# A change to a kernel

A Trainium2 kernel in raw Bass. Each change is traced through the code before it is run; then its result is given, and at the end why.

## The inputs

From the reference program:

~~~python
kernel_name = 'mk_conv_seq_d4_conv_nchw192_85d34d'
~~~

The reference program's inputs, by name, type and shape:

~~~text
x: float32 [4, 192, 56, 56]
L0_conv_bn_gamma: float32 [192]
L0_conv_bn_beta: float32 [192]
L0_conv_qkv_w: float32 [576, 192]
L0_conv_qkv_b: float32 [576]
L0_conv_dm_w: float32 [49, 64, 7, 7]
L0_conv_dm_b: float32 [49]
L0_conv_rel_bias: float32 [49, 6]
L0_conv_proj_w: float32 [192, 192]
L0_conv_proj_b: float32 [192]
L0_conv_c1_w: float32 [768, 192]
L0_conv_c1_b: float32 [768]
L0_conv_c2_w: float32 [192, 768]
L0_conv_c2_b: float32 [192]
L1_conv_wg1: float32 [32, 192]
L1_conv_bn2_g: float32 [32]
L1_conv_bn2_b: float32 [32]
L1_conv_bn2_m: float32 [32]
L1_conv_bn2_v: float32 [32]
L1_conv_wg2: float32 [32, 32]
L1_conv_bg2: float32 [32]
L1_conv_beta: float32 [1]
L1_conv_w1d: float32 [192, 192, 3]
L1_conv_b1d: float32 [192]
L1_conv_bn1_g: float32 [192]
L1_conv_bn1_b: float32 [192]
L1_conv_bn1_m: float32 [192]
L1_conv_bn1_v: float32 [192]
L2_conv_n1g: float32 [192]
L2_conv_n1b: float32 [192]
L2_conv_qkv_w: float32 [576, 192]
L2_conv_qkv_b: float32 [576]
L2_conv_temp: float32 [6, 1, 1]
L2_conv_rpb: float32 [225, 6]
L2_conv_proj_w: float32 [192, 192]
L2_conv_proj_b: float32 [192]
L2_conv_hft_w: float32 [192, 1, 3, 3]
L2_conv_hft_b: float32 [192]
L2_conv_n2g: float32 [192]
L2_conv_n2b: float32 [192]
L2_conv_fc1_w: float32 [768, 192]
L2_conv_fc1_b: float32 [768]
L2_conv_sgn_g: float32 [384]
L2_conv_sgn_b: float32 [384]
L2_conv_sg_w: float32 [384, 1, 3, 3]
L2_conv_sg_b: float32 [384]
L2_conv_fc2_w: float32 [192, 384]
L2_conv_fc2_b: float32 [192]
L3_conv_ln_w: float32 [192]
L3_conv_ln_b: float32 [192]
L3_conv_in_proj_w: float32 [384, 192]
L3_conv_conv_w: float32 [192, 1, 3, 3]
L3_conv_conv_b: float32 [192]
L3_conv_x_proj_w: float32 [4, 20, 192]
L3_conv_dt_proj_w: float32 [4, 192, 12]
L3_conv_dt_proj_b: float32 [4, 192]
L3_conv_A_log: float32 [4, 192, 4]
L3_conv_Ds: float32 [4, 192]
L3_conv_out_norm_w: float32 [192]
L3_conv_out_norm_b: float32 [192]
L3_conv_out_proj_w: float32 [192, 192]
~~~

## The kernel

This version passes the check below. Parts that the changes do not touch are left out, as marked.

~~~python
from contextlib import ExitStack
import numpy as np
import concourse.bass as bass
from concourse import mybir
ACT = mybir.ActivationFunctionType
ALU = mybir.AluOpType
AX = mybir.AxisListType
F32 = mybir.dt.float32
F32R = mybir.dt.float32r
BF16 = mybir.dt.bfloat16
NI, C, HW, W = 4, 192, 3136, 56
EPS = 1e-5
# ... lines 13 to 18 left out
class Prog:
# ... lines 20 to 38 left out
    def ve(self, fn, *waits):
        return self.op("vector", fn, *waits)
    def ac(self, fn, *waits):
        return self.op("scalar", fn, *waits)
    def po(self, fn, *waits):
# ... lines 44 to 147 left out
def at(t, p0, np_, off, *dims):
    if isinstance(t, Bank):
        return Spot(t, p0, np_, off, dims)
    if isinstance(t, tuple):
        t, off = t[0], t[1] + off
    width = 1
    for n in t.shape[1:]:
        width *= n
    return bass.AP(t, p0 * width + off, [[width, np_]] + [list(d) for d in dims])
# ... lines 157 to 177 left out
def tt(out, a, b, op):
    return Act(lambda e: e.tensor_tensor(real(out), real(a), real(b), op), 68 + 1.04 * size(out), pool=100 + 2.2 * size(out))
# ... lines 180 to 202 left out
class Ring:
    def __init__(self, psum, first):
        self.psum, self.first, self.holder = psum, first, [None] * len(first)
    def take(self):
        return Bank(self)
# ... lines 208 to 230 left out
        self.bank, self.p0, self.n, self.off, self.ap = bank, p0, n, off, [(0, n)] + [tuple(x) for x in dims]
# ... lines 232 to 245 left out
    t1 = p.dma(p.sem("n_ld1"), Z[:, :, :], d["c_z"])
    t2 = p.dma(p.sem("n_ld2"), ROW[:, :], d["c_row"], eng="gpsimd")
# ... lines 248 to 267 left out
class Norm:
# ... lines 269 to 287 left out
    def spread(self, kind, waits):
        p = self.p
        bank = self.spreads.take()
# ... lines 291 to 294 left out
    def parts(self, src, copy, *waits):
        (H, R), p = self.rows, self.p
        t1 = copy(H[:, :], src, *waits)
        return t1, p.ve(stt(R[:, :], src, self.k["Z"][:, 3, 0:1], H[:, :].bitcast(F32), ALU.mult, ALU.subtract), t1, self.rows_read)
    def __call__(self, tiles, centre, scale, ready, free=()):
        p = self.p
        p.strand = self.name
        mean = self.stats.take()
        t = self.sums(mean, tiles, range(len(tiles)), (*ready, mean, *self.k["in"]))
        t1, t2 = self.parts(mean[:, 0:224], lambda o, i, *w: p.ac(act(o, i, ACT.Copy), *w), t, self.parted)
        mean.give(t1, t2)
        variance = self.stats.take()
# ... lines 307 to 337 left out
def gated(p, X, gate, waits):
    p.strand, done = "gated", {}
    for j in range(7):
        for m in range(3):
            x = at(X, 0, 128, HW * m + 448 * j, (1, 448))
            done[j] = p.po(ts(x, x, gate[:, m:m + 1], 0.0, ALU.mult, ALU.add), *waits[j])
    return done
def first_norm(p, norms, k, X, x_ready, XN, xn_free, chunks):
    done = {}
    def norm(j):
        xn = lambda m: at(XN, 0, 128, m * HW + 448 * j, (1, 448))
        def centre(m, bank, t):
            return p.ve(tt(xn(m), at(X, 0, 128, m * HW + 448 * j, (1, 448)), bank[:, 0:448], ALU.subtract), t), xn(m)
# ... lines 351 to 356 left out
class Weights:
# ... lines 358 to 361 left out
    def make(self, w, *waits):
# ... lines 363 to 365 left out
        p.ve(tt(L[:, 0, :], w[:, 0, :], H[:, 0, :].bitcast(F32), ALU.subtract), t)
        for img in range(2):
            half = slice(64 * img, 64 * img + 64)
            self.ready = p.ve(tt(L[half, 1, :], w[half, 1 + img, :], H[half, 1, :].bitcast(F32), ALU.subtract))
        return self.ready
    def products(self, out, cols, img, x):
        (H, L, S), half = x, slice(64 * img, 64 * img + 64)
# ... lines 373 to 375 left out
class Parts:
# ... lines 377 to 380 left out
    def make(self, src, *waits, high=None, low=None):
        p = self.p
        high, low = high or p.ac, low or p.po
        k = self.n % len(self.slots)
        self.n += 1
        H, L, S = self.slots[k]
# ... lines 387 to 394 left out
        for img in range(2):
            t2 = low(tt(L[:, img, :], src(img), H[:, img, :].bitcast(F32), ALU.subtract), t, *read)
        for img in range(2):
            t3 = p.ve(tt(S[64 - 64 * img:128 - 64 * img, img, :], half(x, img), S[64 * img:64 * img + 64, img, :].bitcast(F32), ALU.subtract), t)
        return k, self.slots[k], (t, t2, t3)
MIX = ["0", "1", "2", "3", "4", "5", "6", "02", "46", "12", "35", "34", "56", "012", "3456"]
def layer0_qkv(p, ctx, outer, cm, d, PS, q_dram, v_dram):
# ... lines 402 to 437 left out
    for i in range(2):
        zero = p.po(ms(at(QS[i], 0, 128, 0, (29, 96), (28, 2)), 0.0))
# ... lines 440 to 446 left out
    bank = ring.take()
    t_av = p.pe([mm(bank[:, 0:2], swap[:, :], der[:, 4:6])], t_ag, swap_in, bank)
    t1 = p.ve(cp(der[:, 2:4], bank[:, 0:2]), t_av)
    bank.give(t1)
    t2 = p.ve(tt(der[:, 6:7], der[:, 4:5], der[:, 2:3], ALU.subtract), t1)
# ... lines 452 to 463 left out
    bank = ring.take()
# ... lines 465 to 472 left out
    t1 = p.ve(stt(der[:, 12:15], par[:, 4:7], par[:, 10:11], bank[:, 0:3], ALU.mult, ALU.add), t_b)
# ... lines 474 to 478 left out
    def parts(names, rows, wait):
        for name, r in zip(names, rows):
            t = p.ve(cp(DMH[:, MIX.index(name), :], dm(r)), wait)
            t = p.ve(tt(DML[:, MIX.index(name), :], dm(r), DMH[:, MIX.index(name), :].bitcast(F32), ALU.subtract), t)
        return t
    add = lambda o, a, b, *waits: p.po(tt(dm(o), dm(a), dm(b), ALU.add), *waits)
    t = parts(["0", "1", "2", "3", "4", "5", "6"], range(7), dm_in)
    t1 = add(8, 4, 6, add(7, 0, 2, dm_in))
    t1 = add(1, 1, 2, t, t1)
    t1 = add(2, 3, 5, t1)
    t1 = add(5, 5, 6, add(3, 3, 4, t1))
    t = parts(["02", "46", "12", "35", "34", "56"], [7, 8, 1, 2, 3, 5], t1)
    t1 = add(4, 3, 5, add(0, 0, 1, t))
# ... lines 492 to 495 left out
    for n in range(14):
        b, j = divmod(n, 7)
        k = n % 2
        x = lambda m: X[:, b, m * HW + 448 * j:m * HW + 448 * j + 448]
        p.strand = "norm"
        for m in range(3):
            c = 2 * (m == 2)
            tn = p.ve(ts(x(m), x(m), der[:, c:c + 1], der[:, 8 + c // 2:9 + c // 2], ALU.subtract, ALU.mult), x_in[b, m, 1], t_sc)
        kx, parts_x, tx = xs.make(x, tn)
        p.strand = "qk"
        for g in range(3):
            for img in range(2):
                bank = ring.take()
                free = stored_q[k]
                t = p.pe(W.products(bank[:, 0:448], slice(128 * g, 128 * g + 128), img, parts_x), t_w, *tx, bank, free)
                xs.read[kx] += (t,)
                for hd in range(2):
                    for lo in (0, 64):
                        out = at(QS[k], lo, 64, (6 * img + 2 * g + hd) * 232 + (lo == 0), (29, 8), (1, 28))
                        src = at(bank, 64 * hd, 64, int(lo == 0), (56, 8), (2, 28))
                        bias = der[64 * hd:64 * hd + 64, 12 + g:13 + g]
                        if hd:
                            t1 = p.ac(act(out, src, ACT.Identity, bias=bias), t, zero, t_bias, free)
                        else:
                            t2 = p.ve(ts(out, src, bias, None, ALU.add), t, zero, t_bias, free)
                bank.give(t1, t2)
        p.strand = "store"
        for img in range(2):
            stored_q[k] = p.dma(sem_q[k], q_dram[2 * b + img].rearrange("h p n -> p h n")[:, :, 232 * j:232 * j + 232], QS[k][:, img, :, :], t1, t2)
        p.strand = "v"
        for m in range(3):
            bank = ring.take()
            free = stored_v[k]
            if m < 2:
                fns = W.products(bank[:, 0:448], slice(384, 512), m, parts_x)
            else:
                fns = [mm(bank[64 * i:64 * i + 64, 0:448], wq[:, (0, 1 + i)[part], 512:576], x((i, 2)[part]), part == 0, part == 1)
                       for part in range(2) for i in range(2)]
            t = p.pe(fns, tn, *tx, t_w, bank, free)
            t1 = p.ac(act(VS[k][:, m, :], bank[:, 0:448], ACT.Identity, bias=der[:, 15 + (m == 2):16 + (m == 2)]), t, t_bias, free)
            bank.give(t1)
        xs.read[kx] += (t,)
        p.strand = "store"
        for dr, (r, m) in pair_rows(v_dram, b, j):
            stored_v[k] = p.dma(sem_v[k], dr, VS[k][r, m, :], t1)
        stored[b] = (*stored_q, *stored_v)
        if n == 8:
            b_in = [p.dma(sem_b[i], B[:, i, 87:59 * 29], q_dram[i, 0], t_mix, *stored[0]) for i in range(2)]
    p.strand = ""
    return DMH, DML, t_mix, stored, (B, z_b, sem_b, b_in)
def layer0_attention(p, ctx, cm, d, PS, mix, q_dram, v_dram, stored, qk, o_dram):
    nc, ident = p.nc, cm["ident"]
    WH, WL, t_mix = mix
    sb = lambda n, s, dt=F32: ctx.enter_context(nc.sbuf_tensor("la_" + n, s, dt))
    LG = sb("lg", [98, 32, 98])
    SP, TMP = [sb(f"sp{i}", [98, 2, 8, 28]) for i in range(2)], [sb(f"tmp{i}", [98, 392]) for i in range(2)]
    P0, P1, Q1, D1, D3 = (sb(n, [98, 392]) for n in ("p0", "p1", "q1", "d1", "d3"))
    Q0 = sb("q0", [98, 2, 8, 28])
    OS = [sb(f"os{i}", [128, 448]) for i in range(2)]
    ES = [sb(f"es{i}", [98, 8, 49]) for i in range(2)]
    EB = [sb(f"eb{i}", [98, 4 * 266]) for i in range(2)]
    stat = sb("stat", [98, 2, 3, 8])
    par, lb = sb("par", [128, 32]), sb("lb", [98, 18])
    BB, z_b, sem_b, first_in = qk
    B = [BB[:, i, :] for i in range(2)]
    SUM = {n: sb("s" + n, [128, 464]) for n in ("02", "13", "01", "23", "0123")}
    XQ = [[sb(f"x{n}{i}", [128, 16, 31], F32R) for n in "hl"] for i in range(3)]
    VT = sb("vt", [112, 56, 128])
    A = sb("a", [128, 112 * 98])
    VP, VS = lambda n, off, *dims: at(A, 0, n, off, *dims), 7 * 868
    conv_banks, t_banks, x_banks, w_banks = (Ring(PS, r) for r in ((0, 1, 2), (3, 4), (5, 6), (7,)))
    sem_v, sem_o, sem_p = p.sem("la_v"), [p.sem(f"la_o{i}") for i in range(2)], p.sem("la_p")
    units = [(b, h) for b in range(2) for h in range(6)]
    images = [(u, i) for u in range(12) for i in range(2)]
    p.strand = "start"
    par_in = p.dma(sem_p, par[:, :], d["l0_par"])
    t_lb = p.ve(ts(lb[:, 0:6], par[0:98, 13:19], par[0:98, 12:13], None, ALU.add), par_in)
    p.ve(ts(lb[:, 6:12], lb[:, 0:6], 2.0, None, ALU.mult), t_lb)
    t_lb = p.ve(ts(lb[:, 12:18], lb[:, 0:6], -4.0, None, ALU.mult), t_lb)
    z_x = [p.po(ms(at(t, 0, 128, 0, (31, 16), (30, 2)).bitcast(F32), 0.0)) for pair in XQ for t in pair][-1]
    z_e = [p.po(ms(t[:, :], 0.0)) for t in EB][-1]
    b_in, b_read = dict(enumerate(first_in)), [()] * 2
    x_read, sum_read = [z_b, None, None], {n: () for n in SUM}
# ... lines 579 to 585 stand in the diff
        u, i = images[n]
        b, h = units[u]
        b_in[n] = p.dma(sem_b[n % 2], B[n % 2][:, 87:59 * 29], q_dram[2 * b + i, h], *b_read[n % 2], *stored[b])
    def mix_rows(n):
        nonlocal mixed
        quarter = lambda r: at(BB, 0, 128, 64 * 29 * (n % 2) + 29 * r, (116, 16), (1, 29))
        whole = lambda n: at(SUM[n], 0, 128, 0, (29, 16), (1, 29))
        sums = {"02": (quarter(0), quarter(2)), "13": (quarter(1), quarter(3)), "01": (quarter(0), quarter(1)),
                "23": (quarter(2), quarter(3)), "0123": (whole("01"), whole("23"))}
        made = {}
        for name in ("0", "2", "02", "1", "3", "13", "01", "23", "0123"):
            p.strand = "mix"
            if len(name) == 1:
                src, t = quarter(int(name)), b_in[n]
            else:
                x, y = sums[name]
                src = whole(name)
                t = made[name] = p.po(tt(src, x, y, ALU.add), b_in[n], *sum_read[name], *([made["23"]] if name == "0123" else []))
            k = mixed % 3
            mixed += 1
            hi, lo = (at(q, 0, 128, 1, (31, 16), (1, 29)) for q in XQ[k])
            t1 = p.ac(act(hi, src, ACT.Copy), t, x_read[k], z_x)
            t2 = p.po(tt(lo, src, hi.bitcast(F32), ALU.subtract), t1, x_read[k])
            if len(name) > 1:
                sum_read[name] = (t1, t2)
            if name == "0123":
                sum_read["01"], sum_read["23"] = (*sum_read["01"], t), (*sum_read["23"], t)
            if name == "23":
                b_read[n % 2] = (t1, t2)
            yield XQ[k], (t1, t2), k
    def convolve(n):
        nonlocal d_read, q_read
        u, img = images[n]
        b, h = units[u]
        parts = mix_rows(n)
        bias, bias2, bias4 = (lb[:, 6 * i + h:6 * i + h + 1] for i in range(3))
        def product(rows, in_order):
            q, tx, k = next(parts)
            p.strand = "conv"
            bank = conv_banks.take()
            dims, cols = (((31, 15), (1, 28)), 420) if in_order else (((31, 2), (62, 7), (1, 28)), 392)
            terms = [(w, x, i, row, c) for w, x in ((WH, q[0]), (WL, q[0]), (WH, q[1])) for i, row in enumerate(rows) for c in range(4)]
            fns = [mm(bank[0:98, 0:cols], w[:, MIX.index(row), 98 * c:98 * c + 98], at(x, 0, 128, 31 * i + c, *dims), f == 0, f + 1 == len(terms))
                   for f, (w, x, i, row, c) in enumerate(terms)]
            for f in range(0, len(fns), 12):
                t = p.pe(fns[f:f + 12], *tx, t_mix, bank)
            x_read[k] = t
            return bank, t
        flat = lambda t: t[:, :]
        halves = lambda t: at(t, 0, 98, 0, (196, 2), (1, 196))
        in_bank = lambda t, s: at(t, 0, 98, 28 * s, (28, 2), (56, 7), (1, 28))
        rows_of = lambda t, s: at(t, 0, 98, 224, (-196, 2), (1, 196)) if s else at(t, 0, 98, 0, (224, 2), (1, 196))
        out = lambda r: at(LG, 0, 98, 392 * r + 49 * img, (1568, 2), (98, 4), (1, 49))
        by_pair = lambda t: at(t, 0, 98, 0, (196, 2), (1, 4), (4, 49))
        k = n % 2
        def first(rows, s, b=None):
            bank, t = product(rows, True)
            for e, c in ((0, 8), (1, 7)):
                o, i = at(SP[s], 0, 98, 224 * e, (28, c), (1, 28)), at(bank, 0, 98, 28 * e, (56, c), (1, 28))
                waits = (t, t_lb, sp_read[s])
                t1 = p.ac(act(o, i, ACT.Copy) if b is None else act(o, i, ACT.Identity, bias=b), *waits)
            bank.give(t1)
            return t1
        ta = first(("2", "6"), 0)
        bank, t = product(("0", "4"), False)
        t1 = p.ve(tt(halves(TMP[0]), halves(bank), rows_of(SP[0], 0), ALU.add), t, ta, tmp_read[0])
        tp1 = sp_read[0] = p.ve(stt(halves(P1), halves(bank), bias, rows_of(SP[0], 1), ALU.add, ALU.add), t, ta, t_lb, *d_read)
        bank.give(tp1)
        bank, t = product(("02", "46"), False)
        tp0 = tmp_read[0] = p.ve(stt(flat(P0), bank[0:98, 0:392], bias, flat(TMP[0]), ALU.add, ALU.subtract), t, t1)
        bank.give(tp0)
        ta = first(("1", "5"), 1)
        bank, t = product(("3",), True)
        for e, c in ((0, 8), (1, 7)):
            tq0 = p.ve(tt(Q0[:, e, 0:c, :], at(bank, 0, 98, 28 * e, (56, c), (1, 28)), SP[1][:, e, 0:c, :], ALU.add), t, ta, *q_read)
        t1 = sp_read[1] = p.ve(tt(at(TMP[1], 0, 98, 0, (196, 2), (28, 7), (1, 28)), in_bank(bank, 1), SP[1][:, :, 0:7, :], ALU.add), t, ta, tmp_read[1])
        bank.give(t1)
        bank, t = product(("1", "35"), False)
        tq1 = tmp_read[1] = p.ve(tt(flat(Q1), bank[0:98, 0:392], flat(TMP[1]), ALU.subtract), t, t1, *q_read)
        bank.give(tq1)
        p.strand = "join"
        j1 = p.po(tt(flat(D1), flat(P0), flat(Q1), ALU.add), tp0, tq1, *d_read)
        j3 = p.po(tt(halves(D3), halves(P1), rows_of(Q0, 1), ALU.add), tp1, tq0)
        o0 = p.po(tt(out(0), by_pair(P0), at(Q0, 0, 98, 0, (224, 2), (1, 4), (4, 49)), ALU.add), lg_read)
        o2 = p.po(tt(out(2), by_pair(P1), by_pair(Q1), ALU.add), lg_read)
        ta = first(("12", "56"), 0, bias2)
        p.strand = "join"
        j1 = p.po(tt(halves(D1), halves(D1), rows_of(SP[0], 0), ALU.add), j1, ta)
        j3 = sp_read[0] = p.po(tt(halves(D3), rows_of(SP[0], 1), halves(D3), ALU.subtract), j3, ta)
        bank, t = product(("0", "34"), False)
        t1 = p.ve(stt(flat(TMP[0]), bank[0:98, 0:392], bias4, flat(D1), ALU.add, ALU.add), t, j1, tmp_read[0])
        o3 = p.ve(tt(out(3), by_pair(bank), by_pair(D3), ALU.add), t, j3, lg_read)
        bank.give(o3)
        bank, t = product(("012", "3456"), False)
        o1 = tmp_read[0] = p.ve(tt(out(1), by_pair(bank), by_pair(TMP[0]), ALU.subtract), t, t1, lg_read)
        bank.give(o1)
        d_read, q_read = (o1, o2), (o2,)
        lg_done[n] = (o1, o2)
    def softmax(u, py):
        nonlocal lg_read
        p.strand = f"softmax{py % 2}"
        bank = t_banks.take()
        t = lg_read = p.pe([tr(bank[0:98, 98 * j:98 * j + 98], LG[:, 4 * py + j, :], ident[0:98, 0:98]) for j in range(4)],
                           *lg_done[2 * u], *lg_done[2 * u + 1], bank)
        b = py % 2
        lg, es = at(bank, 0, 98, 0, (49, 8), (1, 49)), at(ES[b], 0, 98, 0, (49, 8), (1, 49))
# ... lines 692 to 706 stand in the diff
            bank = x_banks.take()
            n = 84 if c else 112
            e_read[q] = t = p.pe([tr(bank[0:n, 98 * j:98 * j + 98], at(EB[q], 0, 98, 266 * j + 14 * (7 + 8 * c - py), (1, n)),
                                     ident[0:98, 0:98]) for j in range(4)], put, bank, a_read, vp_read[u - u % 2])
            dst = at(A, 0, n, ((64 + 8 * (py - 2) if c else 8 * py) + 4 * q) * 98, (1, 392))
            if q == 0:
                t1 = p.ve(cp(dst, bank[0:n, 0:392]), t)
            else:
                t1 = p.ac(act(dst, bank[0:n, 0:392], ACT.Copy), t)
            a_done[q] = t1
            bank.give(t1)
        p.strand = f"softmax{py % 2}"
    def windows(u):
        nonlocal vt_read
        b, h = units[u]
        p.strand = "windows"
        free, done = (a_read, *stored[1]), [None, None]
        for i in range(2):
            v_in = p.dma(sem_v, at(A, 64 * i, 64, VS, (1, HW)), v_dram[2 * b + i][32 * h:32 * h + 64], *free)
        z = None
        for o, dims in ((0, ((868, 7), (1, 42))), (59 * 14, ((868, 7), (1, 42))), (42, ((14, 56), (1, 3))), (6 * 868 + 53, ((14, 56), (1, 3)))):
            z = p.po(ms(VP(128, o, *dims), 0.0), z, *free)
        for n, cols, src, dst in ((7, 8, 0, 3), (6, 3, 8, 11), (6, 3, 5, 868)):
            t = p.ac(act(VP(128, 42 + dst, (868, n), (14, 56), (1, cols)), VP(128, VS + src, (8, n), (56, 56), (1, cols)), ACT.Copy), v_in, *free)
        for g in range(14):
            bank = x_banks.take()
            wins = range(4 * g, 4 * g + 4)
            part = [(w, 112 if w < 49 else 84) for w in wins]
            tw = p.pe([tr(bank[0:m, 128 * i:128 * i + 128], VP(128, w % 7 * 868 + w // 7 * 112, (1, m)), ident[:, :]) for i, (w, m) in enumerate(part)],
                      t, z, bank, vt_read)
            for m in sorted({m for _, m in part}):
                js = [i for i, (_, k) in enumerate(part) if k == m]
                src = at(bank, 0, m, 128 * js[0], (1, 128 * len(js)))
                dst = at(VT, 0, m, 128 * wins[js[0]], (1, 128 * len(js)))
                if g % 2:
                    tg = p.ve(cp(dst, src), tw)
                else:
                    tg = p.ac(act(dst, src, ACT.Copy), tw)
            bank.give(tg)
            done[g % 2] = tg
        vp_read[u], vt_done[u] = tw, done
    def apply(u):
        nonlocal a_read, vt_read
        b, h = units[u]
# ... lines 751 to 757 stand in the diff
                for c in range(2):
                    for g, (i, ty) in enumerate(four):
                        n, lo = (112, 84)[c], 16 * c
                        fns.append(mm(bank[32 * g:32 * g + 32, 64 * tx + lo:64 * tx + 64],
                                      at(VT, 0, n, 128 * ((ty + c) * 7 + tx) + 64 * i + 32 * (h % 2), (1, 32)),
                                      at(A, 0, n, 64 * c * 98 + 49 * i + 7 * ty + tx, (98, 64 - lo)), c == 0, c == 1))
            t = p.pe(fns, *vt_done[u - u % 2], a_done[0], a_done[1], bank, os_stored[r % 2])
            o, n = OS[r % 2], 32 * len(four)
            t1 = p.ac(act(at(o, 0, n, 0, (56, 8), (8, 7), (1, 8)), at(bank, 0, n, 0, (8, 8), (64, 7), (1, 8)), ACT.Copy), t, os_stored[r % 2])
            bank.give(t1)
            for g, (i, ty) in enumerate(four):
                os_stored[r % 2] = p.dma(sem_o[r % 2], o_dram[2 * b + i, 32 * h:32 * h + 32, 448 * ty:448 * ty + 448], o[32 * g:32 * g + 32, :], t1)
        a_read = vt_read = t
    for u in range(12):
        if u % 2 == 0:
            windows(u)
        for n in (2 * u, 2 * u + 1):
            convolve(n)
            if n + 2 < 24:
                load(n + 2)
        for py in range(8):
            softmax(u, py)
        apply(u)
    p.strand = ""
    return os_stored
def layer0_mlp(p, ctx, cm, d, PS, o_dram, o_stored, x0_dram, gate, X):
    nc, ident = p.nc, cm["ident"]
    sb = lambda n, s, dt=F32: ctx.enter_context(nc.sbuf_tensor("m_" + n, s, dt))
    p.strand = "start"
    NS = 4
    wp, w2 = sb("wp", [128, 3, 192]), sb("w2", [128, 6, 64])
    XS, OI = [sb(f"x{i}", [128, 3, 448]) for i in range(NS)], [sb(f"o{i}", [128, 3, 448]) for i in range(3)]
    W1, WP = Weights(p, ctx, "m_w1", 768), Weights(p, ctx, "m_wp", 192)
    W2H, W2L = sb("w2h", [128, 6, 128], F32R), sb("w2l", [128, 6, 128], F32R)
    xs, os_ = Parts(p, ctx, "m_px", 2), Parts(p, ctx, "m_po", 1)
    H, HH, HL = sb("h", [128, 12, 448]), sb("hh", [128, 12, 448], F32R), sb("hl", [128, 12, 448], F32R)
    w1 = at(H, 0, 128, 0, (768, 3), (1, 768))
    w2r = at(H, 0, 128, 2304, (128, 6), (1, 128))
    wg = sb("wg", [128, 3, 32])
    wd = sb("wd", [128, 3, 192])
    wg2 = sb("wg2", [128, 64])
    par = sb("par", [128, 40])
    con = sb("con", [128, 256])
    G = sb("g", [128, 448])
    gsum = sb("gsum", [64, 2, 7])
    XP = sb("xp", [128, 2, 3, 49])
    FI = sb("fi", [128, 2, 49])
    sm = sb("sm", [128, 160])
    out_banks, p_banks, h_banks, g_banks = (Ring(PS, range(*r)) for r in ((0, 3), (3, 4), (4, 7), (7, 8)))
    sem_w = [p.sem(f"m_w{i}") for i in range(9)]
    sem_x, sem_i = [p.sem(f"m_x{i}") for i in range(NS)], [p.sem(f"m_i{i}") for i in range(3)]
    sem_s = [p.sem(f"m_s{i}") for i in range(NS)]
    PB, C1B, C2B, BN2, BG2, BETA, BN1, B1D, CHID, EPSC = 0, 2, 8, 10, 14, 15, 16, 24, 26, 28
    x_read, o_read, x_stored = [()] * NS, [()] * 3, [None] * NS
    loaded_x, loaded_o = {}, {}
    xd = d["x"].rearrange("b c h w -> b c (h w)")
    def chunk(n, m, r=slice(0, 128)):
        return at(X, r.start, r.stop - r.start, HW * m + 448 * n, (1, 448)) if n < 7 else XS[n % NS][r, m, :]
    def load(n):
        p.strand = "load"
        b, j = divmod(n, 7)
        s, so = n % NS, n % 3
        for dr, (r, m) in pair_rows(o_dram, b, j):
            loaded_o[n] = p.dma(sem_i[so], OI[so][r, m, :], dr, *o_read[so], *o_stored)
        for dr, (r, m) in pair_rows(xd, b, j):
            loaded_x[n] = p.dma(sem_x[s], chunk(n, m, r), dr, *(() if b == 0 else (*x_read[s], x_stored[s])))
    wp_in = p.dma(sem_w[0], wp[:, :, :], d["m_wp"])
    load(0)
    p.strand = "start"
    w1_in = p.dma(sem_w[2], w1, d["m_w1"])
    par_in = p.dma(sem_w[1], par[:, 0:32], d["m_par"])
    w2_in = (p.dma(sem_w[3], w2r, d["m_w2"][:, :, 0:128]), p.dma(sem_w[8], w2[:, :, :], d["m_w2"][:, :, 128:192]))
    load(1)
    p.strand = "start"
    wg_in = p.dma(sem_w[4], wg[:, :, :], d["m_wg"])
    con_in = p.dma(sem_w[5], con[:, :], d["m_con"])
    wd_in = p.dma(sem_w[6], wd[:, :, :], d["m_wd"])
    wg2_in = p.dma(sem_w[7], wg2[:, :], d["m_wg2"])
    load(2)
    p.strand = "start"
# ... lines 838 to 840 left out
    t_w2 = p.ve(tt(W2L[:, :, :], w2r, W2H[:, :, :].bitcast(F32), ALU.subtract), t)
    A2, S2, A1, S1 = 32, 33, 34, 36
    t1 = p.ac(act(sm[:, 0:1], par[:, BN2 + 3:BN2 + 4], ACT.Sqrt, bias=par[:, EPSC:EPSC + 1]), par_in)
    t1 = p.ac(act(sm[:, 1:3], par[:, BN1 + 6:BN1 + 8], ACT.Sqrt, bias=par[:, EPSC:EPSC + 1]))
    t2 = p.ve(rcp(sm[:, 4:7], sm[:, 0:3]), t1)
# ... lines 846 to 849 left out
    p.ve(tt(par[:, S2:S2 + 1], par[:, BN2 + 1:BN2 + 2], sm[:, 8:9], ALU.subtract), t4)
    t_bn = p.ve(tt(par[:, S1:S1 + 2], par[:, BN1 + 2:BN1 + 4], sm[:, 9:11], ALU.subtract))
    x1_done, h_done, h_read = {}, {}, [(t_w2,)] * 12
    def proj(n):
# ... lines 854 to 857 left out
        for m in (2, 0, 1):
            bank = p_banks.take()
# ... lines 860 to 869 left out
    def c1(n):
# ... lines 871 to 873 left out
        for i in range(12):
            p.strand = "c1"
            m, img = divmod(i, 2)
            bank = h_banks.take()
# ... lines 878 to 882 left out
            t3 = p.po(tt(HL[:, i, :], H[:, i, :], HH[:, i, :].bitcast(F32), ALU.subtract), t2, *h_read[i])
            h_done[n, i] = (t1, t2, t3)
        xs.read[k] += (t,)
    def c2(n):
        p.strand = "c2"
        s = n % NS
        out = {m: out_banks.take() for m in (0, 1, 2)}
# ... lines 890 to 902 left out
    def stats(n, x0_done):
# ... lines 904 to 909 left out
        bank = g_banks.take()
# ... lines 911 to 915 left out
        t1 = p.ac(act(G[0:64, :], bank[0:64, 0:448], ACT.Relu, bias=par[0:64, S2:S2 + 1], scale=par[0:64, A2:A2 + 1],
                      accum_out=gsum[:, b, j:j + 1]), t, t_bn)
# ... lines 918 to 926 left out
    def gates(b, t_sum, t_g):
        p.strand = "stats"
        bank = g_banks.take()
        GM, XG, XQ, PM, SI, MK, IDX, YS, Y2 = 0, 1, 2, 3, 4, 5, 80, 84, 88
        t1 = p.ve(red(sm[0:64, GM:GM + 1], gsum[:, b, :], ALU.add), t_g)
        t2 = p.pe([mm(bank[0:64, 0:1], wg2[0:64, :], sm[0:64, GM:GM + 1])], t1, wg2_in, bank)
        if b == 0:
# ... lines 934 to 938 left out
            t8 = p.ve(ts(sm[0:32, PM:PM + 1], sm[0:32, PM:PM + 1], 12582912.0, 12582912.0, ALU.add, ALU.subtract), t7)
# ... lines 940 to 964 left out
        t2 = p.ve(red(sm[:, YS:YS + 3], at(G, 0, 128, 0, (49, 3), (1, 49)), ALU.add), t1)
# ... lines 966 to 999 left out
def window_attention(p, ctx, cm, k3, d, XN, xn_done, PS, b):
# ... lines 1001 to 1030 left out
    for t, n in [(QW[i], 1920) for i in range(2)] + [(VW[i], 1920) for i in range(2)] + \
                [(KX[i], 5952) for i in range(2)] + [(VB[i], 768) for i in range(2)] + [(OC, 372), (SC, 124)]:
        z = p.po(ms(at(t, 0, 128, 0, (1, n)), 0.0))
    t_zero = z
    bank = ring.take()
# ... lines 1036 to 1045 left out
    t1 = p.ve(tt(der[:, 0:6], par[:, QB:QB + 6], bank[:, 0:6], ALU.add), t_b)
# ... lines 1047 to 1059 left out
    e_read, et_read, vb_read = [(), ()], [None, None], [None, None]
# ... lines 1061 to 1065 left out
    def qkv(w, t, m):
# ... lines 1067 to 1069 left out
        bank = ring.take()
# ... lines 1071 to 1094 left out
    def carry(w):
# ... lines 1096 to 1098 left out
        for T, n, ln, lo, dst in ((KX, 12, 496, 372, 0), (QW, 30, 64, 48, 0), (VW, 30, 64, 48, 0)):
            sz = 124 if T is KX else 16
            pool_done = p.po(ts(at(T[b], 0, 128, 0, (ln, n), (1, sz)), at(T[a], 0, 128, lo, (ln, n), (1, sz)),
                                1.0, 0.0, ALU.mult, ALU.add), pool_done, *ready[w], *buf_read[b])
            if w == 8:
                l = 310 if T is KX else 40
                pool_done = p.po(ms(at(T[b], 0, 128, l, (ln, n), (1, ln - l)), 0.0), pool_done)
        carried[a] = pool_done
        return pool_done
    def scores(n):
# ... lines 1109 to 1112 left out
        for slots in ((0, 1), (2,)):
            bank, lo, cols = ring.take(), 256 * slots[0], 256 * len(slots)
            t = p.pe([mm(at(bank, 64 * g, 64, 256 * m - lo, (1, 256)), QW[b][:, m, 128 * i + 64 * g:128 * i + 64 * g + 64],
                         at(KX[b], 0, 128, m * 1984 + 6 * (2 * i + g), (496, 4), (62, 8), (1, 8))) for m in slots for g in range(2)],
                     *ready[w], *e_read[s], bank)
            t1 = p.ve(tt(e[:, lo:lo + cols], bank[:, 0:cols], BS[:, lo:lo + cols], ALU.add), t, bs_in, *e_read[s])
            bank.give(t1)
        t1 = p.ve(red(top[:, s, :], rows, ALU.max), t1)
        t2 = p.ve(tt(rows, rows, at(top, 0, 128, 12 * s, (1, 12), (0, 64)), ALU.subtract), t1)
# ... lines 1122 to 1124 left out
    def sums(n):
# ... lines 1126 to 1130 left out
        t3 = p.po(tt(HA[:, :, :], half(e, 0, 32, 64), half(e, 32, 32, 64), ALU.add), exp_done[n], ha_read)
        for k in (16, 8):
            t3 = p.po(tt(half(HA, 0, k, 32), half(HA, 0, k, 32), half(HA, k, k, 32), ALU.add), t3)
        ha_read = summed[n] = p.ve(red(SU[s][:, :], half(HA, 0, 8, 32), ALU.add), t3, su_read[s])
    def turn(n):
# ... lines 1136 to 1138 left out
        for lo, cnt in ((0, 4), (4, 2)):
            bank = ring.take()
# ... lines 1141 to 1143 left out
            e_read[s] = (t, summed[n])
            bank.give(t1)
        bank = ring.take()
# ... lines 1147 to 1169 left out
    def fold(w, t):
# ... lines 1171 to 1174 left out
        t1 = p.ve(tt(ON[:, :, 0:124], o(0, 124), OC[:, :, :], ALU.add), t, t_zero, carry_done, fold_done)
        t2 = p.ac(act(ON[:, :, 124:372], o(124, 248), ACT.Copy), t1, fold_done)
# ... lines 1177 to 1186 left out
        t8 = p.ve(tt(RL[0:12, 0:n], RI[0:12, 0:n], RH[0:12, 0:n].bitcast(F32), ALU.subtract), t7)
        for m in range(3):
            bank = ring.take()
# ... lines 1190 to 1225 left out
class Padded:
    def __init__(self, p, ctx, name, slots, ring):
        self.t, self.ring = ctx.enter_context(p.nc.sbuf_tensor(name, [128, slots, ring * 58], F32)), ring
        self.zero = p.po(ms(at(self.t, 0, 128, 0, (58, slots * ring), (57, 2)), 0.0))
# ... lines 1230 to 1244 left out
def refine_and_mlp(p, ctx, cm, k3, d, X, O, o_ready, PS, x2_dram, z_dram, b):
# ... lines 1246 to 1272 left out
    bank = mm_banks.take()
# ... lines 1274 to 1298 left out
    def project(j):
# ... lines 1300 to 1302 left out
        for m in range(3):
            ring = mm_banks if m < 2 else spreads
            bank = ring.take()
# ... lines 1306 to 1312 left out
        for m, bank in enumerate(got):
            p_done[j] = p.ac(act(at_o(m, j), bank[:, 0:448], ACT.Identity, bias=par[:, (m == 2):(m == 2) + 1]), t, par_in)
            bank.give(p_done[j])
    def pools(j):
# ... lines 1317 to 1319 left out
        add = lambda out, x, y, *waits: p.po(tt(out, x, y, ALU.add), *waits)
        scale = lambda t, n, f, w: p.po(ts(v(t, 0, (1, n)), v(t, 0, (1, n)), f, 0.0, ALU.mult, ALU.add), w)
# ... lines 1322 to 1338 left out
        for m in range(3):
            out = at(A.t, 0, 128, m * 24 * 58 + 8 * j % 24 * 58 + 1, (58, 8), (2, 28), (1, 2))
            a_done[j] = p.ve(stt(out, at_o(m, j, (56, 8), (2, 28), (1, 2)), 3.0, v(T2, 224 * m, (28, 8), (1, 28), (0, 2)),
                                 ALU.mult, ALU.subtract), t, A.zero, dw_a.get(j - 2))
        pool_read = a_done[j]
    def refine(j):
        for m in range(3):
            p.strand = "refine"
            bank = dw_banks.take()
# ... lines 1348 to 1352 left out
            t2 = p.po(tt(SG, SG, at_o(m, j), ALU.mult), t1)
            x1_done[j] = sg_tiles.read[k] = p.po(tt(at_x(m, j), at_x(m, j), SG, ALU.add), t2)
    def norm_x(j, ready):
        def centre(m, bank, t):
            return p.ve(tt(at_o(m, j), at_x(m, j), bank[:, 0:448], ALU.subtract), t), at_o(m, j)
# ... lines 1358 to 1365 left out
    def fc1(name, img, m, j, dst, *free):
        p.strand = name
        bank = mm_banks.take()
        t = p.pe(W1.products(bank[:, 0:448], slice(128 * m, 128 * m + 128), img, parts[j]), *xn_parts[j], t_w1, bank, *free)
        t1 = p.ac(act(dst, as_rows(bank) if len(dst.ap) == 3 else bank[:, 0:448], ACT.Gelu, bias=b1[:, m:m + 1]), t, t_b, *free)
# ... lines 1371 to 1373 left out
    def halves(j):
# ... lines 1375 to 1381 left out
        def by_pool(i, bank, t_, op):
# ... lines 1383 to 1386 left out
            spread_read = p.po(tt(z, z, at(SP, 0, 128, 0, (56, 8), (1, 56)), op), spread_in)
            return z, m
        def centre(i, bank, t_):
            z, _ = by_pool(i, bank, t_, ALU.subtract)
# ... lines 1391 to 1396 left out
    def gates(j):
        for img in range(2):
            g = gate_of(img, j)
            for m in range(3):
                p.strand = "gate"
                bank = dw_banks.take()
# ... lines 1403 to 1407 left out
                t1 = d_tiles.read[k] = p.po(tt(g[:, m, :], g[:, m, :], D, ALU.mult), t1, z1_done[j, img, m])
            p.strand = "fc2"
            for part in range(2):
                bank = mm_banks.take()
# ... lines 1412 to 1425 left out
    def weights_in(part, *waits):
# ... lines 1427 to 1429 left out
        bank = mm_banks.take()
# ... lines 1431 to 1441 left out
    def in_proj(part, j, out, func, *free):
        p.strand = "xz"[part] + "_in"
        for m in range(3):
            bank = mm_banks.take()
# ... lines 1446 to 1462 left out
    def convolve(j):
        p.strand = "conv"
        for m in range(3):
            bank = dw_banks.take()
# ... lines 1467 to 1496 left out
def selective_scan(p, ctx, cm, d, U, Y, u_ready, PS, b):
    nc, ident = p.nc, cm["ident"]
    sb = lambda n, s, dt=F32: ctx.enter_context(nc.sbuf_tensor(f"ss{b}_" + n, s, dt))
    S = 784
# ... lines 1501 to 1518 left out
    t1 = p.ve(cp(WH[:, :, :], WR), wd_in)
    t_wd = p.ve(tt(WL[:, :, :], WR, WH[:, :, :].bitcast(F32), ALU.subtract), t1)
    t1 = p.ac(act(par[:, 8:40], par[:, 8:40], ACT.Exp), par_in)
# ... lines 1522 to 1524 left out
    for i in range(2):
        t_z = p.po(ms(XD[i][:, :].bitcast(F32), 0.0), t_z)
# ... lines 1527 to 1531 left out
    def x_dbl(img):
        j = len(made[img])
        p.strand = "x_dbl"
        bank = halves.take()
# ... lines 1536 to 1540 left out
        t1 = p.ac(act(xd[0:48, cols], one(bank, 0, 48, 448), ACT.Copy), t, t_z)
        t2 = p.ac(act(bc[0:32, cols], one(bank, 64, 32, 448), ACT.Copy), t)
        t3 = p.ve(tt(xd[64:112, cols], one(bank, 0, 48, 448), xd[0:48, cols].bitcast(F32), ALU.subtract), t1)
        t4 = p.ve(tt(rr[32:64, :], one(bank, 64, 32, 448), bc[0:32, cols], ALU.subtract), t2, rr_read[j % 2])
        bank.give(t3, t4)
        t5 = p.ve(cp(bc[32:64, cols], rr[32:64, :]), t4)
        t6 = rr_read[j % 2] = p.ve(tt(bc[64:96, cols], rr[32:64, :], bc[32:64, cols], ALU.subtract), t5)
# ... lines 1548 to 1557 left out
    def step_size(q, k, m, c, need):
        g, col = q % 2, 2 * k + (m == 2)
        for h in range(2):
            p.strand = "step"
            bank = halves.take()
# ... lines 1563 to 1571 left out
        t2 = p.ac(act(r[:, :], ZB[g][:, :], ACT.Relu, bias=par[:, 48:49], scale=-1.0), t1, r_read[g])
# ... lines 1573 to 1575 left out
        for h in range(2):
            t5 = p.po(tt(as_image(DU[g], h), as_image(DT[g], h), image(U, m * HW, k, c, h), ALU.mult), t4, du_read[g])
# ... lines 1578 to 1587 left out
    def states(x, k, m, c, n, g, t_dt, t_du, need):
# ... lines 1589 to 1594 left out
        bank = b_tiles.take()
        t = spread(bank, k, m, c, n, 0, *need, bank)
        t1 = p.ve(tt(tile(bank), DU[g][:, :], tile(bank), ALU.mult), t, t_du)
# ... lines 1598 to 1607 left out
        bank = c_tile.take()
# ... lines 1609 to 1611 left out
        h_read[h] = cs_read[s] = p.po(tt(HC[q], HS[h][:, :], CS[s][:, :], ALU.mult), scanned, t3, hc_read[q], t_wd)
        return h_read[h]
    def add(x0, k, m, c, parts):
        p.strand = "add"
        for h in range(2):
            bank = halves.take()
# ... lines 1618 to 1644 left out
def scan_output(p, ctx, cm, k3, d, Y, y_ready, PS, x2_dram, z_dram, out, b, following):
# ... lines 1646 to 1673 left out
    def norm_y(j):
        y = lambda m: at(Y, 0, 128, m * HW + 448 * j, (1, 448))
        def centre(m, bank, t):
            return p.ve(tt(y(m), y(m), bank[:, 0:448], ALU.subtract), t), y(m)
# ... lines 1678 to 1682 left out
    def project(j, y_done):
        p.strand = "out"
        s = j % 4
        for m in range(3):
            bank = ring.take()
# ... lines 1688 to 1717 left out
def network(nc, d, out):
# ... lines 1719 to 1724 left out
    with ExitStack() as ctx:
# ... lines 1726 to 1732 left out
        PS = ctx.enter_context(nc.psum_tensor("PS", [128, 8, 512], F32))
# ... lines 1734 to 1780 left out
def pack_l0(i):
# ... lines 1782 to 1800 left out
    for po in range(2):
        for dx in range(8):
            if 0 <= dx - po < 7:
                dmw[dx % 2, :, :, dx // 2, po, :] = dm[:, :, :, dx - po].transpose(1, 2, 0)
# ... lines 1805 to 1945 left out
~~~

## The check

Each version is built for the chip and then run in the instruction-level simulator with its race detector on. The run must end, and the outputs must be finite and agree with the reference within bounds. A version can fail by a data race, a semaphore race, a deadlock, NaN or inf, wrong values, a read of memory that it has not written, or a refusal by the build. The simulator fills memory that was never written with NaN and refuses most reads of bytes that still belong to an earlier tile. The race detector takes semaphore waits and drains, with what follows from them, as order. Queue order serves between TensorE's matmuls and transposes, except in the row-tile case below; on another engine it does not order a compute instruction's write after an earlier compute instruction's read, whatever the distance. It also counts as data races, when nothing orders them, two engines on one PSUM bank and 32-partition quadrant, reads included; two matmuls from different row tiles of one tiling mode into one bank and quadrant; and two Pool instructions in which different Q7 cores both read or both write the same 16 partitions, the cores being counted from each operand's start partition. A wait on an engine's compute instruction covers its earlier compute instructions. Most reads of SBUF or PSUM bytes last written under another tensor's name are refused, padding included.

## Change 1, to the kernel above

~~~diff
--- before.py
+++ after.py
@@ -579,7 +579,7 @@
     mixed = 0
     lg_done, lg_read = {}, None
     sp_read, tmp_read, d_read, q_read = [None] * 2, [None] * 2, [None] * 2, [None] * 2
-    e_read = [z_e, z_e]
+    e_read, es_read = [z_e, z_e], [None, None]
     a_done, a_read, vp_read, vt_done, vt_read, os_stored = {}, None, {}, {}, None, [None, None]
     def load(n):
         p.strand = "load"
@@ -692,15 +692,16 @@
         top, total, inv = (at(stat, 0, 98, b * 24 + 8 * i, (1, 8)) for i in range(3))
         wide = lambda i, q, n: at(stat, 0, 98, b * 24 + 8 * i + 4 * q, (1, n), (0, 7), (0, 7))
         t1 = p.ve(red(top, lg, ALU.max), t)
-        t2 = p.ve(tt(es, lg, at(stat, 0, 98, b * 24, (1, 8), (0, 49)), ALU.subtract), t1)
+        t2 = p.ve(tt(es, lg, at(stat, 0, 98, b * 24, (1, 8), (0, 49)), ALU.subtract), t1, es_read[b])
         bank.give(t2)
         t3 = p.ac(act(es, es, ACT.Exp), t2)
         t4 = p.ve(red(total, es, ALU.add), t3)
         t5 = p.ve(rcp(inv, total), t4)
         for q in range(2):
-            put = p.ve(tt(at(EB[q], 0, 98, 98 + 4 * q, (267, 4), (14, 7), (1, 7)), at(ES[b], 0, 98, 196 * q, (49, 4), (7, 7), (1, 7)),
+            put = (p.ve, p.po)[q](tt(at(EB[q], 0, 98, 98 + 4 * q, (267, 4), (14, 7), (1, 7)), at(ES[b], 0, 98, 196 * q, (49, 4), (7, 7), (1, 7)),
                           wide(2, q, 4), ALU.mult), t5, e_read[q])
             bands(u, py, q, put)
+        es_read[b] = put
     def bands(u, py, q, put):
         p.strand = f"bands{py % 2}"
         for c in range(2 if py >= 2 else 1):
@@ -751,7 +752,7 @@
         p.strand = "apply"
         strips = [(i, ty) for i in range(2) for ty in range(7)]
         for r in range(4):
-            bank = w_banks.take()
+            bank = (w_banks if u < 11 else conv_banks).take()
             four = strips[4 * r:4 * r + 4]
             fns = []
             for tx in range(7):
~~~

### Trace

1. The hunks, in order.
 - Initialisation: `es_read = [None, None]` is added beside `e_read`.
 - `softmax`: `t2`, the write of `ES[b]`, also waits `es_read[b]`. The q=1 `put` (reads `ES[b]` and `inv` in `stat`, writes `EB[1]`) moves from Vector to Pool. `es_read[b]` becomes that put.
 - `apply`: for u = 11 the four banks come from `conv_banks` (0, 1, 2) in place of `w_banks` (7).

2. Is the put legal on Pool? `EB[1]`, `ES[b]` and `stat` all come from `sb`, so they are SBUF; the Trainium skill's GPSIMD page bars only PSUM. Three free dims already run there in `o0 = p.po(tt(out(0), ...))`. The operands all start at partition 0 with 98 rows, so core k handles the same 16 partitions in each, and the zero steps of `wide` only repeat reads. `tt` carries a `pool=` cost. Legal.

3. Does Pool see finished data? `t3` (ACT) writes `ES[b]`; `t4` waits `t3`, `t5` waits `t4`, and the put waits `t5`. `t5` itself writes `inv`. Both reads follow their writers through that chain.

4. Writes of `EB[1]`: in trip u=0, py=0 the put waits `z_e`, the Pool memset of `EB[1]`, so the zero border precedes it by a semaphore. At py=1 it waits `e_read[1]`, the PE transposes of py=0, which waited the earlier put. From py=2 `bands` runs c=0 and 1; `e_read[1]` keeps the second PE instruction, and a wait on it covers the first. Write after read and write after write are both ordered. The transposes take `put`, now a Pool token, in their waits.

5. Can `ES[b]` be overwritten while Pool reads it? py=0 and py=2 share b=0. At py=2 `t2` waits `es_read[0]`, the Pool put of py=0. `t3` writes in place after `t2`. At py=0 of u=1 the token is that of py=6 of u=0. The first trips hold `None`, as `lg_read` does in other waits.

6. `es_read` names only the q=1 put; what of the Vector q=0 read? `t2` also waits `t1`, a Vector instruction of the same strand after that put, and a wait on an engine's compute instruction covers its earlier compute instructions. This assumes a strand keeps its order, which the left-out scheduler decides. The printed code already leaned on the same wait for both puts.

7. `inv` has a new reader but no new wait at its writer. `rcp(inv, total)` of py=2 waits `t4`, which waits `t3`, which waits `t2`, which waited the Pool put of py=0. The hazard is closed transitively. `top` and `total` occupy separate eight-column ranges that Pool never touches.

8. Could the put create a cycle? It waits `t5` and earlier transposes, all recorded before it; `t2` two trips later waits a token already recorded. In `softmax`, `put` is the loop's last value, q=1, and `es_read` is mutated by element, so no `nonlocal` is missing. No cycle appears.

9. `conv_banks` for u = 11: the units loop calls `convolve(22)` and `convolve(23)` before `apply(11)`. Every product bank gets a `give` by its last reader: for `("3",)`, `t1` follows both Q0 reads on Vector; for `first`, the later ACT copy. The matmuls wait `bank`, and each of r=0..3 gives after its ACT copy. With three banks, r=3 waits for whichever holder its ring names.

10. Is stale bank data read? For each tx, c=0 starts all 64 columns and c=1 adds from column 16, covering 0..447 in each 32-row group used. The ACT copy reads exactly n = 32·len(four) rows: 128, and 64 for r=3. Each `first_mm` clears bits for its bank and quadrant, but the preceding tx's pair is complete. K is 112 or 84, so no small row tiles arise.

11. `layer0_mlp` builds a fresh `Ring` over banks 0 to 2. Might `c2` write while ACT still reads? The ACT copies of r=2 and r=3 feed the DMAs in `os_stored`; `load` waits `*o_stored` before filling `OI`, which `proj` needs, and `c2` comes later. Waiting r=2 and r=3 covers the ACT copies of r=0 and r=1. The bodies of `proj` and `c2` are partly left out; the data path still implies this order.

12. No fault was found. The riskiest new access is Pool's read of `ES[b]` and `inv` against the rewrite two trips later, closed by `t2` waiting `es_read[b]` and its chain to `t5`. The bank move rests on ring gives and, at the section's end, on `o_stored`. The forecast is a pass, with some doubt over the hidden scheduler.

Verdict before the run: it passes the check (chance of passing: 86 in 100).

### Result

The version passed the check.

## Why change 1 passed

A near version failed with a data race:

~~~text
RaceCondition: Single-core race (core 0)
WRITE(la_es0) without proper synchronization with prior op READ(la_es0) which is Pool instruction #101, but this WRITE is only synchronized with Pool instructions through #98.
Prior Instruction I-50202 :  PL TensorTensor wait:S[done_vector]>=372 out=[dt.float32@la_eb1_set+102:[[1064, 98], [267, 4], [14, 7], [1, 7]]] in=[dt.float32@la_es0_set+196:[[392, 98], [1, 196]], dt.float32@la_stat_set+20:[[48, 98], [1, 4], [0, 7], [0, 7]]] op=AluOpType.mult  update:S[done_gpsimd]++1
[cut]
~~~

From that version to this one:

~~~diff
--- before.py
+++ after.py
@@ -580,5 +580,5 @@
     lg_done, lg_read = {}, None
     sp_read, tmp_read, d_read, q_read = [None] * 2, [None] * 2, [None] * 2, [None] * 2
-    e_read = [z_e, z_e]
+    e_read, es_read = [z_e, z_e], [None, None]
     a_done, a_read, vp_read, vt_done, vt_read, os_stored = {}, None, {}, {}, None, [None, None]
     def load(n):
@@ -693,5 +693,5 @@
         wide = lambda i, q, n: at(stat, 0, 98, b * 24 + 8 * i + 4 * q, (1, n), (0, 7), (0, 7))
         t1 = p.ve(red(top, lg, ALU.max), t)
-        t2 = p.ve(tt(es, lg, at(stat, 0, 98, b * 24, (1, 8), (0, 49)), ALU.subtract), t1)
+        t2 = p.ve(tt(es, lg, at(stat, 0, 98, b * 24, (1, 8), (0, 49)), ALU.subtract), t1, es_read[b])
         bank.give(t2)
         t3 = p.ac(act(es, es, ACT.Exp), t2)
@@ -702,4 +702,5 @@
                           wide(2, q, 4), ALU.mult), t5, e_read[q])
             bands(u, py, q, put)
+        es_read[b] = put
     def bands(u, py, q, put):
         p.strand = f"bands{py % 2}"
~~~

The riskiest spot is the q=1 put, which now reads `ES[b]` on Pool while the next write of that buffer comes two softmax trips later. `t2` carries `t1`, a Vector token. That covers the q=0 read, a Vector instruction ahead of it, but what it implies about Pool need not reach the q=1 put; in the near run it stopped at Pool #98. The added `es_read[b]`, set by `es_read[b] = put` after the loop, gives `t2` the Pool put itself.

The near version lacks those lines. Its message names a Pool TensorTensor reading `la_es0_set+196` and `la_stat_set+20`, which is the q=1 put for b=0 (196·1, and 16+4). The write is synchronized only through Pool #98, and the put is #101. The write is not printed; likely it is the subtract of `t2`. That, off TensorE, queue order does not serve for a compute instruction's write after an earlier compute instruction's read comes from the check's text.

The later writes follow from the same wait: `t3` waits `t2`, `t4` waits `t3`, and the `rcp` that rewrites `inv` waits `t4`. `EB[1]` is kept by `e_read[q]`, which starts at `z_e`. In the passing kernel both puts were on Vector, and `t1` protected them.

Inside the section the bank move holds by the gives of the product banks' last readers and, for r=3, by `bank.give(t1)` after an earlier copy. The fresh ring of `layer0_mlp` does not see those gives; there the order is that of step 11, through `o_stored`.

The trace in hindsight. The forecast was right. Step 5 decided it: `t2` waits the Pool put of two trips before. Step 6 rightly separates the Vector read, and step 7 carries the order on to `inv`; the near run's message matches the hazard of step 5. 

Step 6 rests on strand order in the left-out scheduler, and step 11 on the left-out bodies of `proj` and `c2`. The pass in the simulator closes both doubts for this version's check only. A chip run is not run.

To carry over. When one reader of a reused SBUF buffer moves to another engine, and no drain or barrier orders the two, check that the buffer's next writer waits that reader's token or a later compute token of its engine, directly or through a chain of waits, because a wait on the old engine need not cover it.
